# A change to a kernel

A Trainium2 kernel in raw Bass. Each change is traced through the code before it is run; then its result is given, and at the end why.

## The inputs

From the reference program:

~~~python
kernel_name = 'mk_flamingo_gated_d2_seqx_r8_0dd4af'
~~~

The reference program's inputs, by name, type and shape:

~~~text
x: float32 [16, 128, 128]
ctx_1024: float32 [16, 128, 128]
g_xattn: float32 [2]
g_ffn: float32 [2]
L0_xattn_Wk_w: float32 [128, 128]
L0_xattn_Wk_b: float32 [128]
L0_xattn_Wq_w: float32 [128, 128]
L0_xattn_Wq_b: float32 [128]
L0_xattn_Wv_w: float32 [128, 128]
L0_xattn_Wv_b: float32 [128]
L0_xattn_Wo_w: float32 [128, 128]
L0_xattn_Wo_b: float32 [128]
L0_ffn_gate_kernel: float32 [128, 8]
L0_ffn_w0_kernel: float32 [8, 128, 256]
L0_ffn_w1_kernel: float32 [8, 128, 256]
L0_ffn_wo_kernel: float32 [8, 256, 128]
L1_xattn_w_cq: float32 [128]
L1_xattn_b_cq: float32 []
L1_xattn_w_c: float32 [128]
L1_xattn_b_c: float32 []
L1_xattn_w_q: float32 [128]
L1_xattn_b_q: float32 []
L1_xattn_W_l: float32 [128, 512]
L1_xattn_b_l: float32 [128]
L1_ffn_w_gate: float32 [512, 128]
L1_ffn_w_up: float32 [512, 128]
L1_ffn_w_down: float32 [128, 512]
~~~

## The kernel

This version passes the check below. Parts that the changes do not touch are left out, as marked.

~~~python
from contextlib import ExitStack
import concourse.bass as bass
from concourse import mybir
ALU = mybir.AluOpType
ACT = mybir.ActivationFunctionType
AX = mybir.AxisListType
F32 = mybir.dt.float32
F32R = mybir.dt.float32r
BF16 = mybir.dt.bfloat16
U32 = mybir.dt.uint32
P = 128
BATCH = 16
PAIRS = BATCH // 2
TOK = 2 * P
HEADS = 16
DH = P // HEADS
HALF = P // 2
EXPERTS = 8
HID = 256
TILES = EXPERTS * HID // P
TPE = HID // P
INNER = 512
NI = INNER // P
EPS = 1e-5
ROUND = 1.5 * 2.0 ** 23
VSTEP = P + DH
SLOTS = 128
AT = {
    "sp.load_a": 0, "sp.store_parts": (56, 72), "sp.fetch_rows": (80, 80), "sp.load_res": 128, "sp.load_f": 384,
    "sp.store": 632,
    "pool.ct_lo": 0, "pool.a_rstd": 0, "pool.part3": (32, 48), "pool.head_sum": (104, 136, 168, 200),
    "pool.head_norm": (112, 144, 176, 208), "pool.x_res": 136, "pool.m_rstd": 240, "pool.top_probs": 280,
    "pool.f_rstd": 416, "pool.y_res": 416, "pool.f_prod": 488, "pool.g_rstd": 512,
    "act.ct_hi": 0, "act.a_xhi": 16, "act.part1": (24, 40), "act.part2": (33, 49),
    "act.head_exp": (104, 136, 168, 200), "act.o_t": (200, 224), "act.m_xhi": 256,
    "act.m_tanh": (264, 272, 280, 288, 296, 304, 312, 320, 328, 336, 344, 352, 360, 368, 376, 384),
    "act.top_exp": 272, "act.f_ct": 432, "act.f_exp": 448, "act.f_an": 456, "act.f_at": 464,
    "act.f_exp_max": 472, "act.f_c2q": 480, "act.g_qt": 528, "act.g_tanh": (536, 552, 568, 584),
    "act.g_pr": (592, 608), "act.g_pq": (596, 612), "act.g_pt": (600, 616),
    "pe.a_xt": 16, "pe.kq": (24, 40), "pe.scores": (96, 128, 160, 192), "pe.v": 120,
    "pe.weighted_v": (200, 200, 224, 224), "pe.out": (208, 232), "pe.m_xt": 256, "pe.gate": 264,
    "pe.up": (264, 272, 280, 288, 296, 304, 312, 320, 328, 336, 344, 352, 360, 368, 376, 384),
    "pe.down": (288, 304, 320, 336, 352, 368, 384, 400), "pe.f_ct": 432, "pe.f_scores": 440, "pe.f_at": 464,
    "pe.f_c2q": 480, "pe.f_z": 496, "pe.g_qt": 528, "pe.g_up": (536, 552, 568, 584), "pe.g_pt": (600, 616),
    "pe.g_down": (608, 624),
    "dve.a_stats": 0, "dve.a_norm": 8, "dve.a_xlo": 16, "dve.part_rest": (24, 40),
    "dve.head_max": (96, 128, 160, 192), "dve.head_shift": (97, 129, 161, 193),
    "dve.head_inv": (111, 143, 175, 207), "dve.v_diag": 120, "dve.x1": (216, 240), "dve.m_stats": 240,
    "dve.m_norm": 248, "dve.m_xlo": 256, "dve.logits": 264, "dve.top2": 264,
    "dve.m_u": (272, 280, 288, 296, 304, 312, 320, 328, 336, 344, 352, 360, 368, 376, 384, 392),
    "dve.m_h": (273, 281, 289, 297, 305, 313, 321, 329, 337, 345, 353, 361, 369, 377, 385, 393),
    "dve.weights": 284, "dve.y": (296, 312, 328, 344, 360, 376, 392, 408), "dve.f_stats": 416,
    "dve.f_norm": 424, "dve.f_max": 440, "dve.f_ainv": 456, "dve.f_max_max": 464, "dve.f_w14": 488,
    "dve.x3": 504, "dve.g_quant": 512, "dve.g_u": (544, 560, 576, 592), "dve.g_p": (545, 561, 577, 593),
    "dve.g_pquant": (562, 594), "dve.out": (616, 632),
}
LAST = max(max(v) if isinstance(v, tuple) else v for v in AT.values())
TURNS = PAIRS + LAST // SLOTS
LOOP_FROM, LOOP_TO = LAST // SLOTS + 1, PAIRS
class Pair:
    def __init__(self, i, c):
        self.i, self.c = i, c
        self.first = isinstance(i, int) and c == 0
    def count(self, per_pair, k):
        return self.i * per_pair + (self.c * per_pair + k)
    def before(self, n=1):
        return Pair(self.i, self.c - n)
    def rows(self):
        return slice(self.c, self.c + 1) if isinstance(self.i, int) else bass.ds(self.i + self.c, 1)
    def after(self):
        return Pair(self.i, self.c + 1) if not isinstance(self.i, int) or self.c + 1 < PAIRS else None
def due(turn, j, step, n=None):
    offset = AT[step] if n is None else AT[step][n]
    if (j - offset) % SLOTS:
        return None
    p = Pair(turn.i, turn.c - (offset - j) // SLOTS)
    return p if not isinstance(turn.i, int) or 0 <= p.c < PAIRS else None
def wait(eng, sem, value):
    if not isinstance(value, int) or value > 0:
        eng.wait_ge(sem, value)
def turns(eng, body):
    for t in range(LOOP_FROM):
        body(Pair(0, t))
    with eng.Fori(0, LOOP_TO - LOOP_FROM) as i:
        body(Pair(i, LOOP_FROM))
    for t in range(LOOP_TO, TURNS):
        body(Pair(0, t))
def build(nc, A, out):
    ctx = ExitStack()
    with ctx:
        def sb(name, shape, dt=F32):
            return ctx.enter_context(nc.sbuf_tensor(name, shape, dt))
        def bank(name, shape=(P, 512)):
            return ctx.enter_context(nc.psum_tensor(name, list(shape), F32))
        def sem(name):
            return ctx.enter_context(nc.semaphore(name))
# ... lines 97 to 126 left out
        ident = sb("ident", [P, P])
# ... lines 128 to 135 left out
        x_res = sb("x_res", [P, 2, P])
# ... lines 137 to 144 left out
        a_xlo = sb("a_xlo", [P, TOK], F32R)
        qk_parts = sb("qk_parts", [P, 2, 3, TOK], BF16)
        qk_rest = sb("qk_rest", [P, 2, TOK])
        k_rows = sb("k_rows", [P, HEADS // 2, TOK], BF16)
        q_rows = sb("q_rows", [P, HEADS // 2, TOK], BF16)
        v_diag = sb("v_diag", [P, 2, HEADS * VSTEP])
        head_max = sb("head_max", [P, 2, HALF])
        shifted = sb("shifted", [P, 2, HEADS, HALF])
        attn = sb("attn", [P, 2, HEADS, P])
        tree = sb("tree", [P, 15, HALF])
        head_inv = sb("head_inv", [P, HALF])
        o_t = sb("o_t", [P, 2, P])
        x1 = sb("x1", [P, 2, P])
        m_st = sb("m_st", [P, 2, 6])
        m_mv = sb("m_mv", [P, 2, 2])
        m_rs = sb("m_rs", [P, 2, 2])
        m_xn = sb("m_xn", [P, 2, P])
        m_xhi = sb("m_xhi", [P, TOK], F32R)
        m_xlo = sb("m_xlo", [P, TOK], F32R)
        logits = sb("logits", [P, 2, EXPERTS])
# ... lines 165 to 173 left out
        weights = sb("weights", [P, 2, EXPERTS])
        m_tanh = sb("m_tanh", [P, 2, TOK])
        m_u = sb("m_u", [P, 2, TOK])
        m_h = sb("m_h", [P, 4, TOK])
# ... lines 178 to 184 left out
        f_ct = sb("f_ct", [P, TOK])
# ... lines 186 to 190 left out
        f_ainv = sb("f_ainv", [P, 2])
        f_an = sb("f_an", [P, 2, P])
        f_at = sb("f_at", [P, TOK])
# ... lines 194 to 199 left out
        f_prod = sb("f_prod", [P, TOK])
        f_q2c = sb("f_q2c", [P, 2])
        f_w14 = sb("f_w14", [P, 2, P])
        y_res = sb("y_res", [P, 2, P])
# ... lines 204 to 228 left out
        ps_d = bank("ps_d")
        ps_a = bank("ps_a")
        ps_f = bank("ps_f")
        ps_g = bank("ps_g")
        parts_dram = nc.dram_tensor("parts_dram", (2, PAIRS, P, 3, TOK), BF16, kind="Internal").ap()
# ... lines 234 to 236 left out
        rows_in = [sem("k_rows_in"), sem("q_rows_in")]
# ... lines 238 to 280 left out
        def _(sp):
            def body(t):
                for j in range(SLOTS):
                    if p := due(t, j, "sp.load_a"):
# ... lines 285 to 288 left out
                        sp.sem_inc(s_sp_passed, 1)
                        sp.dma_start(x_in[:], x_d[p.rows()].rearrange("o s b d -> s (o b) d")).then_inc(ld_a, 16)
                        sp.dma_start(ct_in[:].rearrange("d (b s) -> d b s", b=2),
                                     ct_d[p.rows()].rearrange("o d b s -> d (o b) s")).then_inc(ld_a, 16)
                    for n in range(2):
                        if p := due(t, j, "sp.store_parts", n):
# ... lines 295 to 298 left out
                    for n, rows in enumerate((k_rows, q_rows)):
                        if p := due(t, j, "sp.fetch_rows", n):
                            sp.wait_ge(parts_out[n], p.count(16, 16))
                            sp.sem_inc(s_sp_passed, 1)
                            wait(sp, s_score, p.before().count(4, 4))
                            sp.sem_inc(s_sp_passed, 1)
                            at = 0
                            for a, reps in enumerate((3, 2, 1)):
                                for hq in range(2):
                                    lo = hq * HALF + at * DH
                                    for b in range(reps):
                                        part = a if n == 0 else b
                                        src = parts_dram[n][p.rows(), hq * HALF:(hq + 1) * HALF, part, :]
                                        sp.dma_start(rows[lo + b * DH:lo + (b + 1) * DH, :, :],
                                                     src.rearrange("o (j h) t -> (o j) h t", h=HEADS // 2)
                                                     ).then_inc(rows_in[n], 16)
                                at += reps
                    if p := due(t, j, "sp.load_res"):
                        wait(sp, s_x1, p.before().count(2, 2))
                        sp.sem_inc(s_sp_passed, 1)
                        sp.dma_start(x_res[:], x_d[p.rows()].rearrange("o s b d -> s (o b) d")).then_inc(ld_res, 16)
                    if p := due(t, j, "sp.load_f"):
                        wait(sp, s_fq, p.before().count(1, 1))
                        sp.sem_inc(s_sp_passed, 1)
                        sp.dma_start(ctx_in[:], c_d[p.rows()].rearrange("o s b d -> s (o b) d")).then_inc(ld_f, 16)
                        sp.dma_start(ctf_in[:].rearrange("d (b s) -> d b s", b=2),
                                     ct_d[p.rows()].rearrange("o d b s -> d (o b) s")).then_inc(ld_f, 16)
                    if p := due(t, j, "sp.store"):
                        sp.wait_ge(s_o, p.count(2, 2))
                        sp.sem_inc(s_sp_passed, 1)
                        sp.dma_start(o_d[p.rows()].rearrange("o s b d -> s (o b) d"), o_sb[:]).then_inc(stored, 16)
            turns(sp, body)
            sp.wait_ge(stored, 16 * PAIRS)
        @block.gpsimd
        def _(pool):
            pool.memset(ident[:], 0.0).then_inc(c_id, 1)
            pool.wait_ge(c_id, 1)
            pool.affine_select(out=ident[:], in_=ident[:], compare_op=ALU.not_equal, fill=1.0, base=0,
# ... lines 337 to 344 left out
            pool.wait_ge(c_id, 2)
            pool.tensor_copy(ident_bf[:], ident[:]).then_inc(c_misc, 1)
            pool.memset(v_diag[:], 0.0).then_inc(c_zero, 1)
            pool.wait_ge(c_misc, 7)
            def rstd(p, s_mv, s_rs, mv, rs, readers):
                pool.wait_ge(s_mv, p.count(2, 2))
                wait(pool, readers, p.before().count(2, 2))
                pool.tensor_tensor(rs[:, 0, :], mv[:, :, 1], eps_col[:], ALU.add).then_inc(s_rs, 1)
                pool.wait_ge(s_rs, p.count(2, 1))
                pool.tensor_tensor(rs[:, 1, :], rs[:, 0, :], minus_half[:], ALU.pow).then_inc(s_rs, 1)
            def body(t):
                for j in range(SLOTS):
# ... lines 357 to 369 left out
                    if p := due(t, j, "pool.top_probs"):
                        pool.wait_ge(s_texp, p.count(1, 1))
                        wait(pool, s_w12, p.before().count(4, 4))
                        pool.wait_ge(c_thh, 1)
                        pool.tensor_tensor(tsum[:], texp[:], ones[:, 0:2].unsqueeze(2), ALU.add).then_inc(s_tp, 1)
                        pool.tensor_tensor(texp[:], texp[:], th_half[:].unsqueeze(1).to_broadcast([P, 2, 1]),
                                           ALU.mult).then_inc(s_tp, 1)
# ... lines 377 to 385 left out
                    if p := due(t, j, "pool.y_res"):
                        wait(pool, s_x3, p.before().count(1, 1))
                        pool.wait_ge(s_y, p.count(2 * EXPERTS, 2 * EXPERTS))
                        pool.wait_ge(c_thbo, 2)
                        pool.tensor_tensor(y_res[:], y[:], bl_all[:].unsqueeze(1).to_broadcast([P, 2, P]),
# ... lines 391 to 393 left out
                    if p := due(t, j, "pool.f_prod"):
                        pool.wait_ge(s_fc2, p.count(1, 1))
                        wait(pool, s_fz, p.before().count(1, 1))
                        pool.tensor_tensor(f_prod[:], f_ct[:], f_c2q[:], ALU.mult).then_inc(s_fpr, 1)
                    if p := due(t, j, "pool.x_res"):
                        pool.wait_ge(ld_res, p.count(16, 16))
                        pool.wait_ge(c_thbo, 1)
                        pool.tensor_tensor(x_res[:], x_res[:], bo_all[:].unsqueeze(1).to_broadcast([P, 2, P]),
                                           ALU.add).then_inc(s_xb, 1)
                    for u in range(4):
                        b, k0 = u // 2, HALF * (u % 2)
                        e = attn[:, b, :, k0:k0 + HALF]
                        if p := due(t, j, "pool.head_sum", u):
                            pool.wait_ge(s_exp, p.count(4, u + 1))
                            wait(pool, s_hinv, p.count(4, u))
                            src, at, n = e, 0, HEADS // 2
                            lvl = 0
                            while n:
                                lvl += 1
                                dst = tree[:, at:at + n, :]
                                pool.tensor_tensor(dst, src[:, 0:n, :], src[:, n:2 * n, :], ALU.add).then_inc(s_tree, 1)
                                if n > 1:
                                    pool.wait_ge(s_tree, p.count(16, 4 * u + lvl))
                                src, at, n = dst, at + n, n // 2
                        if p := due(t, j, "pool.head_norm", u):
                            pool.wait_ge(s_hinv, p.count(4, u + 1))
                            pool.tensor_tensor(e, e, head_inv[:].unsqueeze(1).to_broadcast([P, HEADS, HALF]),
                                               ALU.mult).then_inc(s_attn, 1)
            turns(pool, body)
        @block.scalar
        def _(act):
            act.preload_act_table(ACT.Exp)
            for src, dst in (("wq", wqkv_raw[:, 0]), ("wk", wqkv_raw[:, 1]), ("wv", wqkv_raw[:, 2]),
                             ("bq", bqk[:, 0:1]), ("bk", bqk[:, 1:2])):
                act.dma_start(dst, A[src]).then_inc(w_attn, 16)
            act.dma_start(bv_all[:], A["bv"].partition_broadcast(P)).then_inc(w_attn, 16)
            act.dma_start(wo_t[:], A["wo"]).then_inc(w_attn, 16)
# ... lines 431 to 439 left out
            for i, src in enumerate(("w_cq", "w_q", "w_c")):
                act.dma_start(wcq[:, i:i + 1], A[src]).then_inc(w_fin, 16)
            for i, src in enumerate(("b_cq", "b_q", "b_c")):
                act.dma_start(bsum3[:, i:i + 1], A[src].partition_broadcast(P)).then_inc(w_fin, 16)
            act.dma_start(wl[:], A["wl"].rearrange("(k d) o -> d k o", d=P)).then_inc(w_fin, 16)
            act.dma_start(bl_all[:], A["bl"].partition_broadcast(P)).then_inc(w_fin, 16)
# ... lines 446 to 451 left out
            act.wait_ge(c_wq, 1)
            act.activation(wqkv_hi[:], wqkv_raw[:], ACT.Copy).then_inc(c_hi, 1)
            def body(t):
                for j in range(SLOTS):
                    if p := due(t, j, "act.ct_hi"):
                        act.wait_ge(ld_a, p.count(32, 32))
                        wait(act, s_v, p.before().count(1, 1))
                        act.activation(ct_hi[:], ct_in[:], ACT.Copy).then_inc(s_cthi, 1)
                    if p := due(t, j, "act.a_xhi"):
                        act.wait_ge(s_axt, p.count(1, 1))
                        act.activation(a_xhi[:], ps_a[:, 0:TOK], ACT.Copy).then_inc(s_axhi, 1)
                    for n in range(2):
                        if p := due(t, j, "act.part1", n):
# ... lines 465 to 468 left out
                        if p := due(t, j, "act.part2", n):
                            act.wait_ge(s_rest[n], p.count(1, 1))
                            act.activation(qk_parts[:, n, 1], qk_rest[:, n], ACT.Copy).then_inc(s_p2[n], 1)
                    for k in range(TILES):
                        if p := due(t, j, "act.m_tanh", k):
                            act.wait_ge(s_z, p.count(TILES, k + 1))
                            wait(act, s_mu, p.count(TILES, k - 1))
                            act.activation(m_tanh[:, k % 2], ps_z[k % 2][:, 0:TOK], ACT.Tanh,
                                           scale=0.5).then_inc(s_mt, 1)
                    if p := due(t, j, "act.m_xhi"):
                        act.wait_ge(s_mxt, p.count(1, 1))
                        wait(act, s_z, p.before().count(TILES, TILES))
                        act.activation(m_xhi[:], ps_a[:, 0:TOK], ACT.Copy).then_inc(s_mxhi, 1)
                    for u in range(4):
                        if p := due(t, j, "act.head_exp", u):
                            b, k0 = u // 2, HALF * (u % 2)
                            act.wait_ge(s_shift, p.count(4, u + 1))
                            wait(act, s_pv, p.before().count(2, b + 1))
                            act.activation(attn[:, b, :, k0:k0 + HALF], shifted[:, u % 2], ACT.Exp).then_inc(s_exp, 1)
                    for b in range(2):
                        if p := due(t, j, "act.o_t", b):
                            act.wait_ge(s_pv, p.count(2, b + 1))
                            wait(act, s_res, p.before().count(2, b + 1))
                            act.activation(o_t[:, b], ps_a[:, 0:P], ACT.Copy).then_inc(s_ot, 1)
                    if p := due(t, j, "act.top_exp"):
                        act.wait_ge(s_tdf, p.count(1, 1))
                        wait(act, s_tp, p.before().count(5, 5))
                        act.activation(texp[:], tdiff[:], ACT.Exp).then_inc(s_texp, 1)
                    if p := due(t, j, "act.f_ct"):
                        act.wait_ge(s_fct, p.count(1, 1))
                        wait(act, s_fz, p.before().count(1, 1))
                        act.activation(f_ct[:], ps_f[:, 0:TOK], ACT.Copy).then_inc(s_fcs, 1)
                        wait(act, s_fs, p.before().count(1, 1))
                        act.activation(f_ctq[:], ps_f[:, 0:TOK], ACT.Identity, scale=wcq[:, 0:1],
# ... lines 503 to 509 left out
                    if p := due(t, j, "act.f_an"):
                        act.wait_ge(s_fai, p.count(1, 1))
                        wait(act, s_fat, p.before().count(1, 1))
                        for b in range(2):
                            act.activation(f_an[:, b], f_a[:, b], ACT.Identity,
                                           scale=f_ainv[:, b:b + 1]).then_inc(s_fan, 1)
                    if p := due(t, j, "act.f_at"):
                        act.wait_ge(s_fat, p.count(1, 1))
                        wait(act, s_fq, p.before().count(1, 1))
                        act.activation(f_at[:], ps_f[:, 0:TOK], ACT.Copy).then_inc(s_fats, 1)
                    if p := due(t, j, "act.f_exp_max"):
                        act.wait_ge(s_fnmm, p.count(1, 1))
# ... lines 522 to 530 left out
                    if p := due(t, j, "act.f_c2q"):
                        act.wait_ge(s_fq, p.count(1, 1))
                        wait(act, s_fz, p.before().count(1, 1))
                        wait(act, s_fpr, p.before().count(1, 1))
                        act.activation(f_c2q[:], ps_f[:, 0:TOK], ACT.Copy).then_inc(s_fc2, 1)
                    if p := due(t, j, "act.g_qt"):
                        act.wait_ge(s_gqt, p.count(1, 1))
                        wait(act, s_gu, p.before().count(4, 4))
                        act.activation(g_qt[:], ps_g[:, 0:P].bitcast(BF16), ACT.Copy).then_inc(s_gqs, 1)
                    for u in range(4):
                        if p := due(t, j, "act.g_tanh", u):
# ... lines 542 to 545 left out
                    for b in range(2):
# ... lines 547 to 551 left out
                        if p := due(t, j, "act.g_pq", b):
                            act.wait_ge(s_gpr, p.count(2, b + 1))
                            wait(act, s_gpt, p.before().count(2, 2))
                            act.activation(g_pq[:, b], g_pr[:, b], ACT.Copy, bias=-ROUND).then_inc(s_gpq, 1)
                        if p := due(t, j, "act.g_pt", b):
                            act.wait_ge(s_gpt, p.count(2, b + 1))
                            wait(act, s_gd, p.before().count(2, 2))
                            act.activation(g_pt[:, b], ps_g[:, 0:TOK].bitcast(BF16), ACT.Copy).then_inc(s_gpts, 1)
                if t.first:
                    act.wait_ge(w_moe, 64)
                    act.activation(w01_hi[:], w01_raw[:], ACT.Copy).then_inc(c_mhi, 1)
                    act.activation(gate_hi[:], gate_raw[:], ACT.Copy).then_inc(c_mhi, 1)
            turns(act, body)
        @block.tensor
        def _(pe):
            def split_product(dst, hi_w, lo_w, hi_x, lo_x):
                pe.matmul(dst, hi_w, hi_x, start=True, stop=False)
                pe.matmul(dst, lo_w, hi_x, start=False, stop=False)
                return pe.matmul(dst, hi_w, lo_x, start=False, stop=True)
            def body(t):
                for j in range(SLOTS):
                    for u in range(4):
                        if p := due(t, j, "pe.scores", u):
                            b, k0 = u // 2, HALF * (u % 2)
                            if u == 0:
                                for n in range(2):
                                    pe.wait_ge(rows_in[n], p.count(192, 192))
                            wait(pe, s_shift, p.count(4, u))
                            for hp in range(HEADS // 2):
                                for hq in range(2):
                                    r = slice(hq * HALF, hq * HALF + 6 * DH)
                                    last = pe.matmul(ps_sc[:, hq, hp * HALF:(hp + 1) * HALF],
                                                     k_rows[r, hp, b * P:(b + 1) * P],
                                                     q_rows[r, hp, b * P + k0:b * P + k0 + HALF],
                                                     start=True, stop=True, tile_position=(hq * HALF, 0))
                            last.then_inc(s_score, 1)
                    if p := due(t, j, "pe.m_xt"):
                        if n := p.after():
                            pe.wait_ge(s_vd, n.count(2, 2))
                        pe.wait_ge(s_mxn, p.count(2, 2))
                        for b in range(2):
                            last = pe.transpose(ps_a[:, b * P:(b + 1) * P], m_xn[:, b], ident[:])
                        last.then_inc(s_mxt, 1)
                    if p := due(t, j, "pe.gate"):
                        pe.wait_ge(s_mxlo, p.count(1, 1))
                        if p.first:
                            pe.wait_ge(c_mlo, 2)
                        for b in range(2):
                            s = slice(b * P, (b + 1) * P)
                            last = split_product(ps_a[:, b * EXPERTS:(b + 1) * EXPERTS], m_xhi[:, s],
                                                 m_xlo[:, s], gate_hi[:], gate_lo[:])
                        last.then_inc(s_gate, 1)
                    if p := due(t, j, "pe.a_xt"):
                        if t.first:
                            pe.wait_ge(c_id, 2)
                            pe.wait_ge(c_misc, 7)
                        pe.wait_ge(s_axn, p.count(2, 2))
                        wait(pe, s_log, p.before(2).count(1, 1))
                        wait(pe, s_vd, p.before().count(2, 2))
                        for b in range(2):
                            last = pe.transpose(ps_a[:, b * P:(b + 1) * P], a_xn[:, b], ident[:])
                        last.then_inc(s_axt, 1)
                    if p := due(t, j, "pe.kq", 0):
                        if t.first:
                            pe.wait_ge(c_lo, 1)
                        pe.wait_ge(s_ctlo, p.count(1, 1))
                        pe.wait_ge(s_axlo, p.count(1, 1))
# ... lines 619 to 701 left out
                            for k in range(NI):
                                last = pe.matmul(ps_g[:, 0:P], g_pt[:, b, k * P:(k + 1) * P],
                                                 wf_q[:, 2, k * P:(k + 1) * P], start=(k == 0), stop=(k == NI - 1))
                            last.then_inc(s_gd, 1)
                    for b in range(2):
                        if p := due(t, j, "pe.weighted_v", 2 * b):
                            pe.wait_ge(s_attn, p.count(4, 2 * b + 2))
                            if b == 0:
                                pe.wait_ge(s_vd, p.count(2, 2))
                                wait(pe, s_log, p.before().count(1, 1))
                                if n := p.after():
                                    pe.wait_ge(s_rest[1], n.count(1, 1))
                            else:
                                pe.wait_ge(s_x1, p.count(2, 1))
                            for m in range(HEADS // 2):
                                pe.matmul(ps_a[:, 0:P], v_diag[:, b, m * P:(m + 1) * P], attn[:, b, m],
                                          start=(m == 0), stop=False)
                        if p := due(t, j, "pe.weighted_v", 2 * b + 1):
                            for m in range(HEADS // 2, HEADS):
                                last = pe.matmul(ps_a[:, 0:P], v_diag[:, b, m * P:(m + 1) * P], attn[:, b, m],
                                                 start=False, stop=(m == HEADS - 1))
                            last.then_inc(s_pv, 1)
                        if p := due(t, j, "pe.out", b):
                            pe.wait_ge(s_ot, p.count(2, b + 1))
                            pe.matmul(ps_a[:, 0:P], o_t[:, b], wo_t[:], start=True, stop=True).then_inc(s_res, 1)
                    for n in range(EXPERTS):
                        if p := due(t, j, "pe.down", n):
                            pe.wait_ge(s_mh, p.count(TILES, TPE * (n + 1)))
                            wait(pe, s_y, p.count(2 * EXPERTS, 2 * n))
                            for b in range(2):
                                for k in range(TPE):
                                    m = TPE * n + k
                                    last = pe.matmul(ps_d[:, b * P:(b + 1) * P], m_h[:, m % 4, b * P:(b + 1) * P],
                                                     wdn[:, m], start=(k == 0), stop=(k == TPE - 1))
                            last.then_inc(s_dn, 1)
                    for k in range(TILES):
                        if p := due(t, j, "pe.up", k):
                            if k == 0:
# ... lines 740 to 751 left out
        def _(dve):
# ... lines 753 to 760 left out
            dve.tensor_tensor(wqkv_lo[:], wqkv_raw[:], wqkv_hi[:].bitcast(F32), ALU.subtract).then_inc(c_lo, 1)
            def stats(p, src, st, mv, s_st, s_mv, reader):
                wait(dve, s_mv, p.before().count(2, 2))
                for b in range(2):
                    dve.bn_stats(st[:, b], src[:, b]).then_inc(s_st, 1)
                wait(dve, reader, p.before().count(2, 2))
                for b in range(2):
                    dve.wait_ge(s_st, p.count(2, b + 1))
                    dve.sem_inc(s_passed, 1)
                    dve.bn_aggr(mv[:, b], st[:, b]).then_inc(s_mv, 1)
            def normalise(p, dst, src, mv, rs, s_rs, s_done):
                dve.wait_ge(s_rs, p.count(2, 2))
                for b in range(2):
                    dve.tensor_scalar(dst[:, b], src[:, b], mv[:, b, 0:1], rs[:, 1, b:b + 1], ALU.subtract,
                                      ALU.mult).then_inc(s_done, 1)
            def body(t):
                for j in range(SLOTS):
                    for u in range(4):
# ... lines 779 to 784 left out
                        if p := due(t, j, "dve.head_shift", u):
                            sc = ps_sc[:].rearrange("p a (h k) -> p (a h) k", k=HALF)
                            dve.wait_ge(s_hmax, p.count(4, u + 1))
                            wait(dve, s_exp, p.count(4, u - 1))
                            dve.tensor_tensor(shifted[:, u % 2], sc,
                                              head_max[:, u % 2].unsqueeze(1).to_broadcast([P, HEADS, HALF]),
                                              ALU.subtract).then_inc(s_shift, 1)
                        if p := due(t, j, "dve.head_inv", u):
                            dve.wait_ge(s_tree, p.count(16, 4 * u + 4))
                            wait(dve, s_attn, p.count(4, u))
                            dve.reciprocal(head_inv[:], tree[:, 14]).then_inc(s_hinv, 1)
                    if p := due(t, j, "dve.f_stats"):
                        dve.wait_ge(s_y, p.count(2 * EXPERTS, 2 * EXPERTS))
                        stats(p, y, f_st, f_mv, s_fst, s_fmv, s_fc)
                    if p := due(t, j, "dve.f_norm"):
                        wait(dve, s_fq, p.before().count(1, 1))
                        normalise(p, f_c, y, f_mv, f_rs, s_frs, s_fc)
                    if p := due(t, j, "dve.m_xlo"):
                        dve.wait_ge(s_mxhi, p.count(1, 1))
                        dve.tensor_tensor(m_xlo[:], ps_a[:, 0:TOK], m_xhi[:].bitcast(F32),
                                          ALU.subtract).then_inc(s_mxlo, 1)
                    if p := due(t, j, "dve.logits"):
                        dve.wait_ge(s_gate, p.count(1, 1))
                        wait(dve, s_topi, p.before().count(2, 2))
                        dve.tensor_copy(logits[:], ps_a[:, 0:2 * EXPERTS].rearrange("p (b n) -> p b n", b=2)
                                        ).then_inc(s_log, 1)
                    for k in range(TILES):
                        if p := due(t, j, "dve.m_u", k):
                            dve.wait_ge(s_mt, p.count(TILES, k + 1))
                            wait(dve, s_mh, p.count(TILES, k - 1))
                            z = ps_z[k % 2]
                            dve.scalar_tensor_tensor(m_u[:, k % 2], m_tanh[:, k % 2], 1.0, z[:, 0:TOK], ALU.add,
                                                     ALU.mult).then_inc(s_mu, 1)
                        if p := due(t, j, "dve.m_h", k):
                            z = ps_z[k % 2]
                            dve.wait_ge(s_mu, p.count(TILES, k + 1))
                            wait(dve, s_dn, p.count(EXPERTS, k // TPE - 1))
                            dve.tensor_tensor(m_h[:, k % 4], m_u[:, k % 2], z[:, TOK:2 * TOK],
                                              ALU.mult).then_inc(s_mh, 1)
                    if p := due(t, j, "dve.top2"):
                        dve.wait_ge(s_log, p.count(1, 1))
                        for b in range(2):
                            dve.sem_inc(s_passed, 1)
                            dve.max(top[:, b], logits[:, b]).then_inc(s_top, 1)
                        for b in range(2):
                            dve.wait_ge(s_top, p.count(2, b + 1))
                            dve.sem_inc(s_passed, 1)
                            dve.max_index(top_no[:, b], top[:, b], logits[:, b]).then_inc(s_topi, 1)
                        wait(dve, s_texp, p.before().count(1, 1))
                        dve.tensor_tensor(tdiff[:], top[:, :, 1:2], top[:, :, 0:1], ALU.subtract).then_inc(s_tdf, 1)
# ... lines 835 to 837 left out
                    for n in range(EXPERTS):
                        if p := due(t, j, "dve.y", n):
                            dve.wait_ge(s_dn, p.count(EXPERTS, n + 1))
                            if n == 0:
                                dve.wait_ge(s_w, p.count(1, 1))
                                wait(dve, s_fyb, p.before().count(1, 1))
                                wait(dve, s_fc, p.before().count(2, 2))
                            for b in range(2):
                                if n:
                                    dve.wait_ge(s_y, p.count(2 * EXPERTS, 2 * n - 1 + b))
                                dve.scalar_tensor_tensor(y[:, b], ps_d[:, b * P:(b + 1) * P],
                                                         weights[:, b, n:n + 1], (y if n else x1)[:, b],
                                                         ALU.mult, ALU.add).then_inc(s_y, 1)
                    if p := due(t, j, "dve.weights"):
                        dve.wait_ge(s_tp, p.count(5, 5))
# ... lines 853 to 858 left out
                        dve.wait_ge(s_w12, p.count(4, 4))
                        wait(dve, s_y, p.before().count(2 * EXPERTS, 2 * EXPERTS))
                        dve.tensor_tensor(weights[:], w_first[:], w_second[:], ALU.add).then_inc(s_w, 1)
                    for b in range(2):
                        if p := due(t, j, "dve.x1", b):
                            dve.wait_ge(s_res, p.count(2, b + 1))
                            dve.wait_ge(s_xb, p.count(1, 1))
                            wait(dve, s_y, p.before().count(2 * EXPERTS, 2))
                            dve.scalar_tensor_tensor(x1[:, b], ps_a[:, 0:P], th[:, 0:1], x_res[:, b], ALU.mult,
                                                     ALU.add).then_inc(s_x1, 1)
# ... lines 869 to 1025 left out
def kernel(**inputs):
# ... lines 1027 to 1050 left out
    aps = {k: nc.dram_tensor(f"in_{k}", a.shape, mybir.dt.from_np(a.dtype), kind="ExternalInput").ap()
           for k, a in arrays.items()}
    out = nc.dram_tensor("out", (BATCH, P, P), F32, kind="ExternalOutput").ap()
# ... lines 1054 to 1057 left out
~~~

## The check

Each version is built for the chip and then run in the instruction-level simulator with its race detector on. The run must end, and the outputs must be finite and agree with the reference within bounds. A version can fail by a data race, a semaphore race, a deadlock, NaN or inf, wrong values, a read of memory that it has not written, or a refusal by the build. The simulator fills memory that was never written with NaN and refuses most reads of bytes that still belong to an earlier tile.

## Change 1, to the kernel above

~~~diff
--- before.py
+++ after.py
@@ -151,8 +151,8 @@
         head_max = sb("head_max", [P, 2, HALF])
         shifted = sb("shifted", [P, 2, HEADS, HALF])
         attn = sb("attn", [P, 2, HEADS, P])
-        tree = sb("tree", [P, 15, HALF])
-        head_inv = sb("head_inv", [P, HALF])
+        tree = sb("tree", [P, 2, 15, HALF])
+        head_inv = sb("head_inv", [P, 2, HALF])
         o_t = sb("o_t", [P, 2, P])
         x1 = sb("x1", [P, 2, P])
         m_st = sb("m_st", [P, 2, 6])
@@ -306,12 +306,13 @@
                             for a, reps in enumerate((3, 2, 1)):
                                 for hq in range(2):
                                     lo = hq * HALF + at * DH
-                                    for b in range(reps):
-                                        part = a if n == 0 else b
-                                        src = parts_dram[n][p.rows(), hq * HALF:(hq + 1) * HALF, part, :]
-                                        sp.dma_start(rows[lo + b * DH:lo + (b + 1) * DH, :, :],
-                                                     src.rearrange("o (j h) t -> (o j) h t", h=HEADS // 2)
-                                                     ).then_inc(rows_in[n], 16)
+                                    parts = slice(a, a + 1) if n == 0 else slice(0, reps)
+                                    src = parts_dram[n][p.rows(), hq * HALF:(hq + 1) * HALF, parts, :]
+                                    src = src.rearrange("o (j h) r t -> (o r) j h t", h=HEADS // 2)
+                                    if n == 0 and reps > 1:
+                                        src = src.to_broadcast([reps, DH, HEADS // 2, TOK])
+                                    sp.dma_start(rows[lo:lo + reps * DH, :, :],
+                                                 src).then_inc(rows_in[n], 16)
                                 at += reps
                     if p := due(t, j, "sp.load_res"):
                         wait(sp, s_x1, p.before().count(2, 2))
@@ -405,19 +406,19 @@
                         e = attn[:, b, :, k0:k0 + HALF]
                         if p := due(t, j, "pool.head_sum", u):
                             pool.wait_ge(s_exp, p.count(4, u + 1))
-                            wait(pool, s_hinv, p.count(4, u))
+                            wait(pool, s_hinv, p.count(4, u - 1))
                             src, at, n = e, 0, HEADS // 2
                             lvl = 0
                             while n:
                                 lvl += 1
-                                dst = tree[:, at:at + n, :]
+                                dst = tree[:, u % 2, at:at + n, :]
                                 pool.tensor_tensor(dst, src[:, 0:n, :], src[:, n:2 * n, :], ALU.add).then_inc(s_tree, 1)
                                 if n > 1:
                                     pool.wait_ge(s_tree, p.count(16, 4 * u + lvl))
                                 src, at, n = dst, at + n, n // 2
                         if p := due(t, j, "pool.head_norm", u):
                             pool.wait_ge(s_hinv, p.count(4, u + 1))
-                            pool.tensor_tensor(e, e, head_inv[:].unsqueeze(1).to_broadcast([P, HEADS, HALF]),
+                            pool.tensor_tensor(e, e, head_inv[:, u % 2].unsqueeze(1).to_broadcast([P, HEADS, HALF]),
                                                ALU.mult).then_inc(s_attn, 1)
             turns(pool, body)
         @block.scalar
@@ -478,7 +479,7 @@
                     if p := due(t, j, "act.m_xhi"):
                         act.wait_ge(s_mxt, p.count(1, 1))
                         wait(act, s_z, p.before().count(TILES, TILES))
-                        act.activation(m_xhi[:], ps_a[:, 0:TOK], ACT.Copy).then_inc(s_mxhi, 1)
+                        act.activation(m_xhi[:], ps_d[:, 0:TOK], ACT.Copy).then_inc(s_mxhi, 1)
                     for u in range(4):
                         if p := due(t, j, "act.head_exp", u):
                             b, k0 = u // 2, HALF * (u % 2)
@@ -575,7 +576,7 @@
                             b, k0 = u // 2, HALF * (u % 2)
                             if u == 0:
                                 for n in range(2):
-                                    pe.wait_ge(rows_in[n], p.count(192, 192))
+                                    pe.wait_ge(rows_in[n], p.count(96, 96))
                             wait(pe, s_shift, p.count(4, u))
                             for hp in range(HEADS // 2):
                                 for hq in range(2):
@@ -586,11 +587,10 @@
                                                      start=True, stop=True, tile_position=(hq * HALF, 0))
                             last.then_inc(s_score, 1)
                     if p := due(t, j, "pe.m_xt"):
-                        if n := p.after():
-                            pe.wait_ge(s_vd, n.count(2, 2))
+                        wait(pe, s_y, p.before().count(2 * EXPERTS, 2 * EXPERTS))
                         pe.wait_ge(s_mxn, p.count(2, 2))
                         for b in range(2):
-                            last = pe.transpose(ps_a[:, b * P:(b + 1) * P], m_xn[:, b], ident[:])
+                            last = pe.transpose(ps_d[:, b * P:(b + 1) * P], m_xn[:, b], ident[:])
                         last.then_inc(s_mxt, 1)
                     if p := due(t, j, "pe.gate"):
                         pe.wait_ge(s_mxlo, p.count(1, 1))
@@ -598,7 +598,7 @@
                             pe.wait_ge(c_mlo, 2)
                         for b in range(2):
                             s = slice(b * P, (b + 1) * P)
-                            last = split_product(ps_a[:, b * EXPERTS:(b + 1) * EXPERTS], m_xhi[:, s],
+                            last = split_product(ps_d[:, b * EXPERTS:(b + 1) * EXPERTS], m_xhi[:, s],
                                                  m_xlo[:, s], gate_hi[:], gate_lo[:])
                         last.then_inc(s_gate, 1)
                     if p := due(t, j, "pe.a_xt"):
@@ -606,7 +606,6 @@
                             pe.wait_ge(c_id, 2)
                             pe.wait_ge(c_misc, 7)
                         pe.wait_ge(s_axn, p.count(2, 2))
-                        wait(pe, s_log, p.before(2).count(1, 1))
                         wait(pe, s_vd, p.before().count(2, 2))
                         for b in range(2):
                             last = pe.transpose(ps_a[:, b * P:(b + 1) * P], a_xn[:, b], ident[:])
@@ -708,7 +707,6 @@
                             pe.wait_ge(s_attn, p.count(4, 2 * b + 2))
                             if b == 0:
                                 pe.wait_ge(s_vd, p.count(2, 2))
-                                wait(pe, s_log, p.before().count(1, 1))
                                 if n := p.after():
                                     pe.wait_ge(s_rest[1], n.count(1, 1))
                             else:
@@ -727,6 +725,8 @@
                     for n in range(EXPERTS):
                         if p := due(t, j, "pe.down", n):
                             pe.wait_ge(s_mh, p.count(TILES, TPE * (n + 1)))
+                            if n == 0:
+                                pe.wait_ge(s_log, p.count(1, 1))
                             wait(pe, s_y, p.count(2 * EXPERTS, 2 * n))
                             for b in range(2):
                                 for k in range(TPE):
@@ -791,8 +791,8 @@
                                               ALU.subtract).then_inc(s_shift, 1)
                         if p := due(t, j, "dve.head_inv", u):
                             dve.wait_ge(s_tree, p.count(16, 4 * u + 4))
-                            wait(dve, s_attn, p.count(4, u))
-                            dve.reciprocal(head_inv[:], tree[:, 14]).then_inc(s_hinv, 1)
+                            wait(dve, s_attn, p.count(4, u - 1))
+                            dve.reciprocal(head_inv[:, u % 2], tree[:, u % 2, 14]).then_inc(s_hinv, 1)
                     if p := due(t, j, "dve.f_stats"):
                         dve.wait_ge(s_y, p.count(2 * EXPERTS, 2 * EXPERTS))
                         stats(p, y, f_st, f_mv, s_fst, s_fmv, s_fc)
@@ -801,12 +801,12 @@
                         normalise(p, f_c, y, f_mv, f_rs, s_frs, s_fc)
                     if p := due(t, j, "dve.m_xlo"):
                         dve.wait_ge(s_mxhi, p.count(1, 1))
-                        dve.tensor_tensor(m_xlo[:], ps_a[:, 0:TOK], m_xhi[:].bitcast(F32),
+                        dve.tensor_tensor(m_xlo[:], ps_d[:, 0:TOK], m_xhi[:].bitcast(F32),
                                           ALU.subtract).then_inc(s_mxlo, 1)
                     if p := due(t, j, "dve.logits"):
                         dve.wait_ge(s_gate, p.count(1, 1))
                         wait(dve, s_topi, p.before().count(2, 2))
-                        dve.tensor_copy(logits[:], ps_a[:, 0:2 * EXPERTS].rearrange("p (b n) -> p b n", b=2)
+                        dve.tensor_copy(logits[:], ps_d[:, 0:2 * EXPERTS].rearrange("p (b n) -> p b n", b=2)
                                         ).then_inc(s_log, 1)
                     for k in range(TILES):
                         if p := due(t, j, "dve.m_u", k):
~~~

### Trace

1. The diff, in order.
 - `tree` becomes `[P, 2, 15, HALF]` and `head_inv` becomes `[P, 2, HALF]` (SBUF, +3840 and +256 bytes per partition).
 - `sp.fetch_rows` issues one DMA per (a, hq) instead of one per repeat, with a 4-D source from `parts_dram`, into `k_rows`/`q_rows`, on `rows_in[n]`.
 - `pool.head_sum` takes slot `u % 2` of `tree`, and its `s_hinv` wait goes from u to u - 1. `pool.head_norm` reads `head_inv[:, u % 2]`.
 - `act.m_xhi` reads `ps_d` instead of `ps_a`.
 - `pe.scores` waits for 96 on `rows_in`.
 - `pe.m_xt` drops its `s_vd` wait, adds an `s_y` wait on the previous pair, and writes `ps_d`.
 - `pe.gate` writes `ps_d`.
 - `pe.a_xt` and `pe.weighted_v` drop their `s_log` waits.
 - `pe.down` n = 0 adds an `s_log` wait.
 - `dve.head_inv` takes slots, and its `s_attn` wait goes to u - 1.
 - `dve.m_xlo` and `dve.logits` read `ps_d`.
 - `AT` is not altered.

2. Fetch count. Per n, a runs over 3 values and hq over 2, giving 6 DMAs and 6 * 16 = 96. The old count was (3+2+1) * 2 * 16 = 192. `p.count(96, 96)` gives 96 for pair 0, 192 for pair 1 and 768 for pair 7. The new constant matches.

3. Fetch contents. With a = 0, reps = 3, hq = 0, the destination is rows 0 to 23. The K source holds part 0 with shape `[1, 8, 8, 256]`, broadcast to `[3, 8, 8, 256]`. The old code wrote part a = 0 three times at b * 8. The Q source is parts 0..2 with r outermost, so row b * 8 + j gets part b, as before. For a = 1, lo = 24 and reps = 2; for a = 2, lo = 40 and reps = 1. Together they cover 48 rows, which is `6 * DH`. The values agree.
 The destination is 3-D `[24, 8, 256]` and the source 4-D, with equal element counts (24 * 8 * 256 = 49152). Each destination keeps partitions in dim 0 and names each element once, and a source may repeat. Whether the builder accepts unequal ranks cannot be read from the printed lines, so this remains a risk of refusal, not a finding.

4. Tree slots. Does `head_sum` u overwrite a slot still being read? Slot u % 2 was last read by `head_inv` of u - 2. The wait `p.count(4, u - 1)` gives, for pair 1, values 3, 4, 5, 6 for u = 0..3. Value 3 is the previous pair's u = 2, and value 4 its u = 3, which are the right readers. For pair 0, u = 0 and 1 give -1 and 0 and are skipped. `head_norm` u - 1 (112, 144, 176) also precedes `head_sum` u (136, 168, 200) on Pool and waits for `s_hinv` of u, so the order is stricter still. The internal `s_tree` waits keep their values 4u + lvl. Closed.

5. `head_inv` slots. `dve.head_inv` u overwrites what `head_norm` u - 2 read, and `s_attn >= 4p + u - 1` is that instruction's increment. The reader waits for `s_hinv` at u + 1 and takes the same `u % 2`. Closed.

6. Space grows by 4096 bytes per partition. The total cannot be formed because allocations are left out.

7. `ps_a` after the removed waits. `s_log` guarded `ps_a` against `dve.logits` reading it, and that read is now of `ps_d`. The `s_vd` wait in `pe.m_xt` kept the transpose off the next pair's data in `ps_a`, and it no longer writes there. The remaining printed `ps_a` users keep `s_vd`, `s_rest`, `s_x1` and `s_ot`. Nothing printed opens here.

8. `ps_d` within one pair. `m_xt` writes columns 0..255, `m_xhi` waits for `s_mxt`, and `m_xlo` waits for `s_mxhi`. `gate` waits for `s_mxlo` before writing columns 0..15, and `logits` waits for `s_gate`. `down` n = 0 waits for `s_log` at p.count(1, 1), so it does not overwrite the logits. Each hand-over is ordered.

9. `ps_d` between pairs. Previously only `down` and `y` are seen there, spread over offsets 288 to 408, while `m_xt` of the next pair falls 128 later, at 256 + 128 = 384. Is the new wait reachable there?
 The line is `wait(pe, s_y, p.before().count(2 * EXPERTS, 2 * EXPERTS))`. For pair 0, `before()` has c = -1, so the value is -16 + 16 = 0 and it is skipped. For pair 1 it is 0 + 16 = 16. For pair 2 it is 32.

10. Place pair 1's `m_xt` in the PE stream. The offset 256 has remainder 0 and quotient 2, so it comes at turn 3, j = 0. `LAST` is 632, so `LOOP_FROM` is 5 and turn 3 is an unrolled turn.
 Pair 0's `pe.down` offsets are 288, 304, 320, 336, 352, 368, 384, 400. Indices n = 0 to 5 fall in turn 2 at j = 32 to 112. Index 6 falls at turn 3, j = 0, and index 7 at turn 3, j = 16. In the body at j = 0 the `pe.m_xt` block is printed before the `pe.down` block. So `down` 6 and `down` 7 of pair 0 both stand after pair 1's `m_xt` in the PE stream.

11. Value of `s_y` at that point. `dve.y` n adds two increments after `dve.wait_ge(s_dn, p.count(EXPERTS, n + 1))`. PE has issued `down` 0 to 5, so `s_dn` can reach only 6, and `y` n = 0..5 brings `s_y` to 12. `y` n = 6 needs `s_dn >= 7`, given by `down` 6, which sits behind the PE wait for `s_y >= 16`. No other printed instruction increments `s_y` or `s_dn`, and the uses of these counts (`2 * EXPERTS` per pair) leave no room for another. PE waits on DVE for `y` 6 and 7, and DVE waits on PE for `down` 6 and 7. This is a closed cycle on every schedule.

12. Could the other engines break it? The wait sits in PE's own instruction stream, and later PE work cannot be reached past it. The Trainium skill describes the PE reorder window as an LDWEIGHTS pull-ahead, with matmuls kept in program order. The cycle stands.

13. Anything met earlier? In turns 0 to 2, pair 0's `m_xt` skips the wait and its `ps_d` chain is ordered by step 8. The fetch, tree and `head_inv` changes closed on their counts. One earlier candidate is a build refusal of the DMA ranks in step 3, which is possible but unsupported. The certain fault is the cycle at turn 3, j = 0, with `s_y` stuck at 12 against 16. The forecast is a deadlock.

Verdict before the run: it deadlocks (chance of passing: 3 in 100).

### Result

The version deadlocked.

~~~text
DeadlockException: Deadlock detected!
simulate(): machine quiescent with 6 timeline(s) still parked — deadlock:
  Core 0: DVE waits for ACT, ACT waits for PE, PE waits for DVE.
  The program has branches, so an instruction said to be still to come may never run.
  Core 0: DVE is stuck at I-4751 (TensorTensor, kernel.py:804): s_mxhi (Sem168) is 1 and must be >= 2. ACT I-1189 (Activation, kernel.py:482) would add 1, but comes 3 instructions after I-1185, where ACT is stuck; 4 more instructions would add to it.
  Core 0: ACT is stuck at I-1185 (EventSemaphore, just before kernel.py:477): s_z (Sem180) is 15 and must be >= 16. PE I-2517 (Matmult, kernel.py:571) would add 1, but comes 13 instructions after I-2502, where PE is stuck; 80 more instructions would add to it.
  Core 0: PE is stuck at I-2502 (EventSemaphore, just before kernel.py:593): s_y (Sem185) is 12 and must be >= 16. DVE I-4796 (TensorScalarPtr, kernel.py:848) would add 1, but comes 30 instructions after I-4751, where DVE is stuck; 83 more instructions would add to it.
  Core 0: PL is stuck at I-556 (EventSemaphore, just before kernel.py:353): s_amv (Sem131) is 6 and must be >= 8. DVE I-4762 (BNStatsAggregate, kernel.py:770) would add 1, but comes 7 instructions after I-4751, where DVE is stuck; 5 more instructions would add to it.
  Core 0: SP is stuck at I-162 (EventSemaphore, just before kernel.py:297): s_k3 (Sem147) is 3 and must be >= 4. PL I-585 (TensorTensor, kernel.py:367) would add 1, but comes 17 instructions after I-556, where PL is stuck; 2 more instructions would add to it.
~~~

## Trying a fix

Steps 9 to 11 found this cycle: PE's `s_y` at 12 against 16 is pair 1's `pe.m_xt` wait. `s_mxhi` at 1 and `s_z` at 15 show DVE and ACT behind it. This repair gives `ps_d` to the gate chain between pair 0's `y` 5 and `down` 6.

~~~diff
--- before.py
+++ after.py
@@ -41,5 +41,5 @@
     "pe.weighted_v": (200, 200, 224, 224), "pe.out": (208, 232), "pe.m_xt": 256, "pe.gate": 264,
     "pe.up": (264, 272, 280, 288, 296, 304, 312, 320, 328, 336, 344, 352, 360, 368, 376, 384),
-    "pe.down": (288, 304, 320, 336, 352, 368, 384, 400), "pe.f_ct": 432, "pe.f_scores": 440, "pe.f_at": 464,
+    "pe.down": (288, 304, 320, 336, 352, 368, 392, 400), "pe.f_ct": 432, "pe.f_scores": 440, "pe.f_at": 464,
     "pe.f_c2q": 480, "pe.f_z": 496, "pe.g_qt": 528, "pe.g_up": (536, 552, 568, 584), "pe.g_pt": (600, 616),
     "pe.g_down": (608, 624),
@@ -588,5 +588,5 @@
                             last.then_inc(s_score, 1)
                     if p := due(t, j, "pe.m_xt"):
-                        wait(pe, s_y, p.before().count(2 * EXPERTS, 2 * EXPERTS))
+                        wait(pe, s_y, p.before().count(2 * EXPERTS, 2 * EXPERTS - 4))
                         pe.wait_ge(s_mxn, p.count(2, 2))
                         for b in range(2):
@@ -728,4 +728,7 @@
                             if n == 0:
                                 pe.wait_ge(s_log, p.count(1, 1))
+                            if n == EXPERTS - 2:
+                                if q := p.after():
+                                    pe.wait_ge(s_log, q.count(1, 1))
                             wait(pe, s_y, p.count(2 * EXPERTS, 2 * n))
                             for b in range(2):
~~~

`m_xt` now waits for 12, which `y` 5 supplies. `down` 6 moves to 392, behind `gate` in the body at j = 8, and waits for the next pair's `s_log`; on DVE `logits` stands before `y` 6. So `ps_d` has one owner at a time, and the last pair skips the wait. New risks are a left-out user of `ps_d` or `pe.up` wait, and a fetch or `ps_a` fault that the deadlock hid. No space is added, so a pass is likely. Chance of passing: 82 in 100.

The patched version passed the check.

The patched version passed, as forecast; it was not run on a chip. The pass bears out the hand-over: `m_xt` waits for `s_y` 12, and `down` 6 waits for the next pair's `s_log`. For the left-out users of `ps_d` and the left-out `pe.up` waits, only the run speaks. This cures the fault and keeps the move to `ps_d`. It gives up an overlap: the older pair's last two `down` groups cannot start before the next pair's `logits`. No run tested the fetch or the tree slots alone.

## Why change 1 failed

The deciding rule comes from the code and the message: each engine's stream runs its waits in order, so a count that the stream itself must help to produce after the wait is never reached. In the passing kernel the same offsets were safe, because the transpose used `ps_a` and had no `s_y` wait. A chip would hang too (not run). The Trainium skill's page on debugging hangs names unsatisfiable semaphore waits as a cause.

The trace in hindsight. The forecast was right. Steps 10 and 11 decided it, and they hold. Step 11 gave the cycle as PE and DVE over `s_dn`. That dependency is real, but the run parked DVE sooner, at `m_xlo`, with ACT in the ring at the `m_tanh` wait, since `up` 15 also stands behind PE's wait. Step 3's doubt about unequal DMA ranks is settled: the program was built and ran, and the patched version passed with those lines unchanged. Step 6's open space total is settled for the same reason. Step 7 judged only the printed `ps_a` users; for the left-out ones there is only the pass, in the simulator.

To carry over. When a buffer in a software-pipelined schedule is moved to a bank used by a later stage, compare the first user's offset plus the slot period with the last writer's and reader's offsets of the previous pair. A wait whose count depends on work that its own engine issues only after the wait cannot be met.
